# A change to a kernel

A Trainium2 kernel in raw Bass. Each change is traced through the code before it is run; then its result is given, and at the end why.

## The inputs

The reference program's inputs, by name, type and shape:

~~~text
L0_attn_out: float32 [16, 512, 128]
L0_attn_W_write: float32 [128, 128]
L0_attn_W_read: float32 [128, 128]
L0_attn_decay: float32 [2]
L0_attn_log_alpha: float32 [2]
L0_ffn_router_w: float32 [8, 128]
L0_ffn_w1: float32 [8, 256, 128]
L0_ffn_b1: float32 [8, 256]
L0_ffn_w2: float32 [8, 128, 256]
L0_ffn_b2: float32 [8, 128]
L0_c: float32 [16, 128]
L0_wmod: float32 [128, 768]
~~~

## The kernel

This version passes the check below. Parts that the changes do not touch are left out, as marked.

~~~python
from contextlib import ExitStack
import concourse.bass as bass
from concourse import mybir
F32 = mybir.dt.float32
F32R = mybir.dt.float32r
U32 = mybir.dt.uint32
ALU = mybir.AluOpType
ACT = mybir.ActivationFunctionType
P = 128
EPS = 1e-5
GATE_FLOOR = 0.25
E_CONST = 2.718281828459045
SA, CA, GA, SB, CB, GB = range(6)
HALVES = 2
class Batch:
    def __init__(self, pair, k=0):
        self.n = pair * 2 + k
        self.par = k % 2
        self.half = pair + k // 2
    def next(self):
        later = Batch(0, 0)
        later.n, later.par, later.half = self.n + 1, 1 - self.par, self.half + self.par
        return later
def wait(engine, semaphore, value):
    if isinstance(value, int) and value <= 0:
        return
    engine.wait_ge(semaphore, value)
def stand_alone(engine, passed):
    engine.sem_inc(passed, 1)
def adaln_retention_moe(nc, x, w_write, w_read, decay, log_alpha, router_w, w1, b1, w2, b2, c, wmod, out):
    B, T, D = x.shape
    H = decay.shape[0]
    DH = D // H
    E, F = b1.shape
    NC = T // P
    NM = 6
    EH = E * HALVES
    assert D == P and F == HALVES * P and T == 512 and H == 2 and EH == 16 and B % 2 == 0
    LAST = (B - 4) // 2
    PIECES = 4
    EP = E // PIECES
    combine_dram = nc.dram_tensor("combine_rows", [2, NC, E, P], F32, kind="Internal").ap()
    with ExitStack() as ctx:
        def sb(name, shape, dt=F32):
            return ctx.enter_context(nc.sbuf_tensor(name, shape, dt))
        def psum(name, shape):
            return ctx.enter_context(nc.psum_tensor(name, shape, F32))
        def sem(name):
            return ctx.enter_context(nc.semaphore(name))
        ident = sb("ident", [P, P])
        ones = sb("ones", [P, P])
        minus_half = sb("minus_half", [P, 4])
# ... lines 53 to 66 left out
        dtmp = sb("dtmp", [P, 4, 3])
        gelu_warm = sb("gelu_warm", [P, 3])
        loggam = sb("loggam", [P, 3])
        chunk_decay = sb("chunk_decay", [P, 1])
        c_sb = sb("c_sb", [B, P])
# ... lines 72 to 132 left out
        ps_mid = [psum(f"ps_mid{i}", [P, T]) for i in range(2)]
        ps_y = [psum(f"ps_y{i}", [P, T]) for i in range(2)]
        bank0 = psum("bank0", [P, T])
        bank1 = psum("bank1", [P, T])
        bank2 = psum("bank2", [P, T])
        bank3 = psum("bank3", [P, T])
        N_SMALL = 5
        N_DECAY = 1 + 2 * H
# ... lines 141 to 163 left out
        def chunks(ap):
            return ap.rearrange("p (c d) -> p c d", d=P)
# ... lines 166 to 180 left out
        weights_turned = sem("weights_turned")
        weights_hi = sem("weights_hi")
# ... lines 183 to 195 left out
        ln_moments = [sem(f"ln_moments{i}") for i in range(2)]
        scores_masked = sem("scores_masked")
        wk_scaled = sem("wk_scaled")
        updates_masked = sem("updates_masked")
        states_ready = sem("states_ready")
        z_ready = sem("z_ready")
        x1_ready = sem("x1_ready")
        h2_lo_ready = sem("h2_lo_ready")
        logits_copied = sem("logits_copied")
        router_step = sem("router_step")
        dve_passed = sem("dve_passed")
        sp_passed = sem("sp_passed")
        gap_ready = sem("gap_ready")
        hot_scaled = sem("hot_scaled")
        combine_ready = sem("combine_ready")
        g_lo_ready = sem("g_lo_ready")
        y_weighted = sem("y_weighted")
        f_scaled = sem("f_scaled")
        out_ready = sem("out_ready")
        eps_added = [sem(f"eps_added{i}") for i in range(2)]
        rstd_ready = [sem(f"rstd_ready{i}") for i in range(2)]
        normalized = [sem(f"normalized{i}") for i in range(2)]
        pool_passed = sem("pool_passed")
        rk_scaled = sem("rk_scaled")
        ga_h_ready = sem("ga_h_ready")
        gap_exp_ready = sem("gap_exp_ready")
        y_added = sem("y_added")
        ROUTER_STEPS = 7
        START = 12
        PREPARE = ({12: (0,), 13: (1,), 15: (2,)}, {4: (3, 4), 5: (5, 6), 6: (7,)})
        def first(a):
            return isinstance(a.n, int) and a.n == 0
        def blocks_of(q):
            hi, lo = (w1_hi, w1_lo) if q < 4 else (w2_hi, w2_lo)
            es = slice(4 * (q % 4), 4 * (q % 4) + 4)
            return (ps_mid + ps_y)[q % 4], hi[:, es, :], lo[:, es, :]
        def run_slots(engine, slot):
            slot(None, None, Batch(0, 0), None, PREPARE[0])
            slot(None, Batch(0, 0), Batch(0, 1), None, PREPARE[1])
            slot(Batch(0, 0), Batch(0, 1), Batch(0, 2), None)
            for k in (1, 2):
                slot(Batch(0, k), Batch(0, k + 1), Batch(0, k + 2), Batch(0, k - 1))
            with engine.Fori(1, LAST, 1) as pair:
                for k in (1, 2):
                    slot(Batch(pair, k), Batch(pair, k + 1), Batch(pair, k + 2), Batch(pair, k - 1))
            slot(Batch(LAST, 1), Batch(LAST, 2), Batch(LAST, 3), Batch(LAST, 0))
            slot(Batch(LAST, 2), Batch(LAST, 3), None, Batch(LAST, 1))
            slot(Batch(LAST, 3), None, None, Batch(LAST, 2))
            slot(None, None, None, Batch(LAST, 3))
        with nc.Block() as block:
            @block.sync
            def _(sp):
                sp.dma_start(c_sb[:], c).then_inc(s_c, 16)
                sp.dma_start(chunks(x_in[:, 0, :]), x_rows[0]).then_inc(x_loaded[0], 16)
                sp.dma_start(wmod_sb[:], wmod).then_inc(s_wmod, 16)
                sp.dma_start(decay_all[:], decay.partition_broadcast(P)).then_inc(s_decay, 16)
                for h in range(H):
                    rows = slice(h * DH, (h + 1) * DH)
                    sp.dma_start(decay_row[rows, :], decay[h:h + 1].partition_broadcast(DH)).then_inc(s_decay, 16)
                    sp.dma_start(alpha_row[rows, :], log_alpha[h:h + 1].partition_broadcast(DH)).then_inc(s_decay, 16)
                for dst, src in ((ww_sb, w_write), (wr_sb, w_read), (rw_sb, router_w), (b2_sb, b2)):
                    sp.dma_start(dst[:], src).then_inc(s_small, 16)
                sp.dma_start(b1_sb[:], b1.rearrange("e (a f) -> (e a) f", a=HALVES)).then_inc(s_small, 16)
                sp.dma_start(chunks(x_in[:, 1, :]), x_rows[1]).then_inc(x_loaded[1], 16)
                for q in range(4):
                    es = slice(4 * q, 4 * q + 4)
                    sp.dma_start(w1_raw[:, es, :],
                                 w1.rearrange("e (a f) h -> f (e a) h", a=HALVES)[:, es, :]).then_inc(w1_loaded, 16)
                for q in range(4):
                    es = slice(2 * q, 2 * q + 2)
                    sp.dma_start(w2_raw[:, es, :], w2.rearrange("e h f -> h e f")[:, es, :]).then_inc(w2_loaded, 16)
                def hold(semaphore, value):
                    wait(sp, semaphore, value)
                    stand_alone(sp, sp_passed)
                def load_x(a):
                    hold(x1_ready, a.n - 1)
                    sp.dma_start(chunks(x_in[:, a.par, :]), x_rows[a.n]).then_inc(x_loaded[a.par], 16)
                def store(f):
                    hold(out_ready, f.n + 1)
                    sp.dma_start(out_rows[f.n], chunks(out_sb[:, f.par, :])).then_inc(out_stored[f.par], 16)
                def spread_combine(a):
                    hold(combine_copied, a.n + 1)
                    for j in range(PIECES):
                        hold(combine_loaded[a.par][j], 16 * a.half)
                    sp.dma_start(combine_dram[a.par].rearrange("c e t -> (c e) t"),
                                 combine_t[:]).then_inc(combine_stored, 16)
                    hold(combine_stored, 16 * (a.n + 1))
                    hold(y_weighted, E * (a.n - 1))
                    for j in range(PIECES):
                        es = slice(j * EP, (j + 1) * EP)
                        sp.dma_start(combine_all[:, a.par, :, es, :],
                                     combine_dram[a.par, :, es, :].partition_broadcast(P)).then_inc(
                                         combine_loaded[a.par][j], 16)
                def slot(b, late, early, f, prepare={}):
                    if f is not None:
                        store(f)
                    if isinstance(late, Batch) and early is not None and not (isinstance(early.n, int) and early.n == B - 1):
                        load_x(early.next())
                    if late is not None:
                        spread_combine(late)
                run_slots(sp, slot)
                for i in range(2):
                    sp.wait_ge(out_stored[i], 16 * (B // 2))
            @block.tensor
            def _(pe):
                mm, turn = nc.tensor.matmul, nc.tensor.transpose
                def w1_block(m, k):
                    if k == 0:
                        if first(m):
                            pe.wait_ge(weights_lo, 8)
                        pe.wait_ge(h2_hi_ready, m.n + 1)
                        pe.wait_ge(h2_lo_ready, m.n + 1)
                    wait(pe, g_hi_ready, EH * m.n + k - 1)
                    dst = ps_mid[k % 2][:]
                    mm(dst, w1_hi[:, k, :], h2_hi[:, m.par, :], start=True, stop=False)
                    mm(dst, w1_hi[:, k, :], h2_lo[:, m.par, :], start=False, stop=False)
                    mm(dst, w1_lo[:, k, :], h2_hi[:, m.par, :], start=False, stop=True).then_inc(mid_ready, 1)
                def w2_block(b, k):
                    e = k // 2
                    if k % 2 == 0:
                        wait(pe, y_weighted, E * b.n + e - 1)
                    pe.wait_ge(g_lo_ready, EH * b.n + k + 1)
                    dst = ps_y[e % 2][:]
                    mm(dst, w2_hi[:, k, :], g_hi[:, k % 4, :], start=(k % 2 == 0), stop=False)
                    mm(dst, w2_hi[:, k, :], g_lo[:, k % 4, :], start=False, stop=False)
                    mm(dst, w2_lo[:, k, :], g_hi[:, k % 4, :], start=False, stop=(k % 2 == 1)).then_inc(y_parts, 1)
                def turn_four(dst, src, done):
                    for i in range(NC):
                        last = turn(dst[:, i * P:(i + 1) * P], src[:, i * P:(i + 1) * P], ident[:])
                    last.then_inc(done, 1)
                def turn_xhat(a):
                    pe.wait_ge(normalized[0], a.n + 1)
                    wait(pe, z_ready, a.n)
                    turn_four(bank0, xhat[:, 0, :], xhat_turned)
                def turn_ffn(f, late):
                    pe.wait_ge(f_scaled, f.n + 1)
                    if late is not None:
                        pe.wait_ge(values_copied, late.n + 1)
                    else:
                        pe.wait_ge(logits_copied, B)
                    turn_four(bank1, f_t, ffn_turned)
                def scores(a):
                    pe.wait_ge(h_ready, a.n + 1)
                    if first(a):
                        pe.wait_ge(small_ready, 1)
                    wait(pe, h2_hi_ready, a.n)
                    wait(pe, reads_copied, a.n)
                    for i in range(NC):
                        for h in range(H):
                            rows = slice(h * DH, (h + 1) * DH)
                            last = mm([bank2, bank3][h][:, i * P:(i + 1) * P], h_t[rows, i * P:(i + 1) * P],
                                      h_t[rows, i * P + 1:(i + 1) * P + 1], start=True, stop=True)
                    last.then_inc(scores_ready, 1)
                    for i in range(NC - 1):
                        last = turn(bank0[:, i * P:(i + 1) * P], h_t[:, i * P:(i + 1) * P], ident[:])
                    last.then_inc(wk_turned, 1)
                def values(a):
                    wait(pe, logits_copied, a.n)
                    for i in range(NC):
                        last = mm(bank1[:, i * P:(i + 1) * P], h_t[:, i * P + 1:(i + 1) * P + 1], wwt[:],
                                  start=True, stop=True)
                    last.then_inc(values_ready, 1)
                def updates(a):
                    pe.wait_ge(wk_scaled, a.n + 1)
                    pe.wait_ge(values_copied, a.n + 1)
                    pe.wait_ge(scores_masked, a.n + 1)
                    for i in range(NC - 1):
                        last = mm(bank2[:, i * P:(i + 1) * P], wk_g[:, i * P:(i + 1) * P], v_sb[:, i * P:(i + 1) * P],
                                  start=True, stop=True)
                    last.then_inc(updates_ready, 1)
                def reads(a):
                    pe.wait_ge(states_ready, 2 * (a.n + 1))
                    wait(pe, combine_copied, a.n)
                    pe.wait_ge(rk_scaled, a.n + 1)
                    for i in range(NC):
                        cols = slice(i * P, (i + 1) * P)
                        if i:
                            mm(bank3[:, cols], state[:, i - 1, :], rk_g[:, (i - 1) * P:i * P], start=True, stop=False)
                        for h in range(H):
                            last = mm(bank3[h * DH:(h + 1) * DH, cols], v_sb[:, i * P + h * DH:i * P + (h + 1) * DH],
                                      kept[:, h, cols], start=(i == 0), stop=True)
                    last.then_inc(reads_ready, 1)
                def mix(a):
                    pe.wait_ge(reads_copied, a.n + 1)
                    mm(bank0[:], wrt[:], r_t[:], start=True, stop=True).then_inc(mixed_ready, 1)
                def turn_z(a):
                    pe.wait_ge(z_ready, a.n + 1)
                    wait(pe, out_ready, a.n - 1)
                    turn_four(bank1, z_t, z_turned)
                def turn_xhat2(a):
                    pe.wait_ge(normalized[1], a.n + 1)
                    turn_four(bank2, xhat[:, 1, :], xhat2_turned)
                def router(a):
                    pe.wait_ge(h2_ready, a.n + 1)
                    for i in range(NC):
                        last = mm(bank1[:, i * E:(i + 1) * E], h2[:, i * P:(i + 1) * P], rwt[:], start=True, stop=True)
                    last.then_inc(logits_ready, 1)
                def turn_combine(a, early):
                    pe.wait_ge(combine_ready, a.n + 1)
                    if early is not None:
                        pe.wait_ge(scores_masked, early.n + 1)
                    turn(bank3[0:NC * E, 0:P], combine[:].rearrange("p c e -> p (c e)"),
                         ident[:]).then_inc(combine_turned, 1)
                def turn_weights(q):
                    bank, _, _ = blocks_of(q)
                    pe.wait_ge(w1_loaded if q < 4 else w2_loaded, 64)
                    wait(pe, weights_lo, q - 3)
                    for j in range(4):
                        eh = 4 * (q % 4) + j
                        src = w1_raw[:, eh, :] if q < 4 else w2_raw[:, eh // 2, (eh % 2) * P:(eh % 2 + 1) * P]
                        last = turn(bank[:, j * P:(j + 1) * P], src, ident[:])
                    last.then_inc(weights_turned, 1)
                early_parts = {10: turn_xhat, 12: scores, 13: values}
                late_parts = {1: reads, 2: mix, 4: turn_z, 9: turn_xhat2, 11: router}
                def slot(b, late, early, f, prepare={}):
                    for k in range(EH):
                        if b is not None and k + 2 < EH:
                            w1_block(b, k + 2)
                        elif late is not None and b is not None and k + 2 >= EH:
                            w1_block(late, k + 2 - EH)
                        elif late is not None and b is None and k == START:
                            w1_block(late, 0)
                            w1_block(late, 1)
                        if late is not None and k in late_parts:
                            late_parts[k](late)
                        if early is not None and k in early_parts:
                            early_parts[k](early)
                        for q in prepare.get(k, ()):
                            turn_weights(q)
                        if late is not None and k == 14:
                            turn_combine(late, early)
                        if f is not None and k == 3:
                            turn_ffn(f, late)
                        if b is not None:
                            w2_block(b, k)
                        if early is not None and k == 15:
                            updates(early)
                pe.wait_ge(s_pool, 2)
                pe.wait_ge(silu_ready, 1)
                nc.tensor.transpose(bank3[:, NM * B:(NM + 1) * B], silu_c[:, 3, :], ident[0:B, 0:B]).then_inc(s_turn, 1)
                pe.wait_ge(s_wmod, 16)
                pe.wait_ge(silu_copied, 1)
                for j in range(NM):
                    last = nc.tensor.matmul(bank3[:, j * B:(j + 1) * B], wmod_sb[:, j * P:(j + 1) * P], silu_ct[:],
                                            start=True, stop=True)
                last.then_inc(s_turn, 1)
                pe.wait_ge(s_small, 16 * N_SMALL)
                nc.tensor.transpose(bank2[:, 0:P], ww_sb[:], ident[:])
                nc.tensor.transpose(bank2[:, P:2 * P], wr_sb[:], ident[:])
                nc.tensor.transpose(bank2[:, 256:256 + E], rw_sb[:], ident[0:E, 0:E])
                nc.tensor.transpose(bank2[:, 272:272 + EH], b1_sb[:], ident[0:EH, 0:EH])
                nc.tensor.transpose(bank2[:, 288:288 + E], b2_sb[:], ident[0:E, 0:E]).then_inc(s_turn, 1)
                run_slots(pe, slot)
            @block.scalar
            def _(act):
                def hidden(m, k):
                    s = EH * m.n + k
                    act.wait_ge(mid_ready, s + 1)
                    wait(act, g_lo_ready, s - 3)
                    nc.scalar.activation(g[:, k % 4, :], ps_mid[k % 2][:], ACT.Gelu,
                                         bias=b1t[:, k:k + 1]).then_inc(g_ready, 1)
                    wait(act, y_parts, s - 3)
                    nc.scalar.activation(g_hi[:, k % 4, :], ps_mid[k % 2][:], ACT.Gelu,
                                         bias=b1t[:, k:k + 1]).then_inc(g_hi_ready, 1)
                def modulated_h(a):
                    act.wait_ge(xhat_turned, a.n + 1)
                    act.wait_ge(cur_ready, a.n + 1)
                    wait(act, values_ready, a.n)
                    wait(act, rk_scaled, a.n)
                    wait(act, ga_h_ready, a.n)
                    nc.scalar.activation(h_t[:, 1:1 + T], bank0[:], ACT.Identity, bias=cur[:, a.par, SA:SA + 1],
                                         scale=cur[:, a.par, CA:CA + 1]).then_inc(h_ready, 1)
                    if first(a):
                        decay_powers()
                def decay_powers():
                    act.wait_ge(log_gamma_ready, 1)
                    act.wait_ge(lag_clipped, 1)
                    for h in range(H):
                        nc.scalar.activation(mask[:, h, :], lag[:], ACT.Exp, scale=loggam[:, h:h + 1]).then_inc(mask_powers, 1)
                    act.wait_ge(s_pool, 4)
                    for h in range(H):
                        nc.scalar.activation(wk_decay[:, :, h * DH:(h + 1) * DH],
                                             back[:].rearrange("p (a b) -> p a b", a=3), ACT.Exp,
                                             scale=loggam[:, h:h + 1])
                    nc.scalar.activation(rk_decay[:], steps[:], ACT.Exp, scale=loggam[:, H:H + 1])
                    nc.scalar.activation(chunk_decay[:], loggam[:, H:H + 1], ACT.Exp,
                                         scale=float(P)).then_inc(powers_ready, 1)
                def copy_values(a):
                    act.wait_ge(values_ready, a.n + 1)
                    wait(act, reads_ready, a.n)
                    nc.scalar.activation(v_sb[:], bank1[:], ACT.Copy).then_inc(values_copied, 1)
                def copy_reads(a):
                    act.wait_ge(reads_ready, a.n + 1)
                    wait(act, mixed_ready, a.n)
                    nc.scalar.activation(r_t[:], bank3[:], ACT.Copy).then_inc(reads_copied, 1)
                def modulated_h2(a):
                    act.wait_ge(xhat2_turned, a.n + 1)
                    wait(act, logits_ready, a.n)
                    wait(act, h2_lo_ready, a.n)
                    bias, scale = cur[:, a.par, SB:SB + 1], cur[:, a.par, CB:CB + 1]
                    nc.scalar.activation(h2[:], bank2[:], ACT.Identity, bias=bias, scale=scale).then_inc(h2_ready, 1)
                    wait(act, mid_ready, EH * (a.n - 1))
                    nc.scalar.activation(h2_hi[:, a.par, :], bank2[:], ACT.Identity, bias=bias,
                                         scale=scale).then_inc(h2_hi_ready, 1)
                def copy_combine(a):
                    act.wait_ge(combine_turned, a.n + 1)
                    wait(act, combine_stored, 16 * a.n)
                    nc.scalar.activation(combine_t[:], bank3[0:NC * E, 0:P], ACT.Copy).then_inc(combine_copied, 1)
                def weights_high(q):
                    bank, hi, _ = blocks_of(q)
                    act.wait_ge(weights_turned, q + 1)
                    nc.scalar.activation(hi, chunks(bank[:]), ACT.Copy).then_inc(weights_hi, 1)
                early_parts = {10: modulated_h, 13: copy_values}
                late_parts = {1: copy_reads, 9: modulated_h2, 14: copy_combine}
                def slot(b, late, early, f, prepare={}):
                    for k in range(EH):
                        if b is not None and k + 2 < EH:
                            hidden(b, k + 2)
                        elif late is not None and b is not None and k + 2 >= EH:
                            hidden(late, k + 2 - EH)
                        elif late is not None and b is None and k == START:
                            nc.scalar.activation(gelu_warm[:], loggam[:], ACT.Gelu)
                            hidden(late, 0)
                            hidden(late, 1)
                        if late is not None and k in late_parts:
                            late_parts[k](late)
                        if early is not None and k in early_parts:
                            early_parts[k](early)
                        for q in prepare.get(k, ()):
                            weights_high(q)
                act.wait_ge(s_c, 16)
                nc.scalar.activation(silu_c[:, 0, :], c_sb[:], ACT.Exp, scale=-1.0).then_inc(exp_c_ready, 1)
                act.wait_ge(s_decay, 16 * N_DECAY)
                nc.scalar.activation(dtmp[:, 0, 0:H], decay_all[:], ACT.Exp, scale=-1.0)
                nc.scalar.activation(dtmp[:, 0, H:H + 1], decay_row[:], ACT.Exp, scale=-1.0)
                nc.scalar.activation(alpha_row[:], alpha_row[:], ACT.Exp).then_inc(exp_decay_ready, 1)
                act.wait_ge(gamma_ready, 1)
                nc.scalar.activation(loggam[:], dtmp[:, 2, :], ACT.Ln).then_inc(log_gamma_ready, 1)
                run_slots(act, slot)
            @block.vector
            def _(dve):
                tt, ts, stt = nc.vector.tensor_tensor, nc.vector.tensor_scalar, nc.vector.scalar_tensor_tensor
                def split(m, k):
                    s = EH * m.n + k
                    dve.wait_ge(g_hi_ready, s + 1)
                    wait(dve, y_parts, s - 3)
                    tt(g_lo[:, k % 4, :], g[:, k % 4, :], g_hi[:, k % 4, :].bitcast(F32),
                       ALU.subtract).then_inc(g_lo_ready, 1)
                def weigh(b, e):
                    dve.wait_ge(y_parts, EH * b.n + 2 * e + 2)
                    if e % EP == 0:
                        dve.wait_ge(combine_loaded[b.par][e // EP], 16 * (b.half + 1))
                    wait(dve, y_added, (E - 1) * b.n + {0: -1, 1: 0, 2: 1}.get(e, e - 2))
                    stt(out=chunks(y_w[:, e % 2, :]), in0=chunks(ps_y[e % 2][:]), scalar=b2t[:, e:e + 1],
                        in1=combine_all[:, b.par, :, e, :], op0=ALU.add, op1=ALU.mult).then_inc(y_weighted, 1)
                def statistics(a, which, src):
                    for i in range(NC):
                        last = nc.vector.bn_stats(stats[:, which, i, :], src[:, i * P:(i + 1) * P])
                    last.then_inc(ln_stats[which], 1)
                def aggregate(a, which):
                    dve.wait_ge(ln_stats[which], a.n + 1)
                    wait(dve, normalized[which], a.n)
                    stand_alone(dve, dve_passed)
                    for i in range(NC):
                        last = nc.vector.bn_aggr(moments[:, which, i, :], stats[:, which, i, :])
                    last.then_inc(ln_moments[which], 1)
                def start(a):
                    dve.wait_ge(x_loaded[a.par], 16 * (a.half + 1))
                    statistics(a, 0, x_in[:, a.par, :])
                    aggregate(a, 0)
                def pick_modulation(a):
                    if first(a):
                        modulation()
                    wait(dve, z_ready, a.n - 1)
                    nc.vector.tensor_copy(cur[:, a.par, :], mods[:, a.n, :]).then_inc(cur_ready, 1)
                    if first(a):
                        small_weights()
                def mask_scores(a):
                    dve.wait_ge(scores_ready, a.n + 1)
                    if first(a):
                        dve.wait_ge(s_mask, H)
                        dve.wait_ge(powers_ready, 1)
                    wait(dve, reads_ready, a.n)
                    tt(kept[:, 0, :], bank2[:], mask[:, 0, :], ALU.mult)
                    tt(kept[:, 1, :], bank3[:], mask[:, 1, :], ALU.mult).then_inc(scores_masked, 1)
                def scale_wk(a):
                    dve.wait_ge(wk_turned, a.n + 1)
                    wait(dve, updates_ready, a.n)
                    tt(chunks(wk_g[:]), chunks(bank0[:, 0:3 * P]), wk_decay[:], ALU.mult).then_inc(wk_scaled, 1)
                def states(a):
                    dve.wait_ge(updates_ready, a.n + 1)
                    wait(dve, reads_ready, a.n)
                    tt(state[:], chunks(bank2[:, 0:3 * P]), same_head[:], ALU.mult).then_inc(updates_masked, 1)
                    dve.wait_ge(updates_masked, a.n + 1)
                    for i in (1, 2):
                        stt(out=state[:, i, :], in0=state[:, i - 1, :], scalar=chunk_decay[:], in1=state[:, i, :],
                            op0=ALU.mult, op1=ALU.add).then_inc(states_ready, 1)
                        dve.wait_ge(states_ready, 2 * a.n + i)
                def gate_mixed(a):
                    dve.wait_ge(mixed_ready, a.n + 1)
                    dve.wait_ge(ga_h_ready, a.n + 1)
                    wait(dve, z_turned, a.n)
                    stt(out=z_t[:], in0=bank0[:], scalar=cur[:, a.par, GA:GA + 1], in1=ga_h[:], op0=ALU.mult,
                        op1=ALU.add).then_inc(z_ready, 1)
                def residual(a):
                    dve.wait_ge(z_turned, a.n + 1)
                    tt(x1[:, a.par, :], x_in[:, a.par, :], bank1[:], ALU.add).then_inc(x1_ready, 1)
                    dve.wait_ge(x1_ready, a.n + 1)
                    statistics(a, 1, x1[:, a.par, :])
                def aggregate_x1(a):
                    aggregate(a, 1)
# ... lines 607 to 619 left out
                def route_indices(a):
                    done = ROUTER_STEPS * a.n
                    for i in range(NC):
                        last = nc.vector.max_index(top_idx[:, i, :], top_val[:, i, :], logits[:, i, :])
                    last.then_inc(router_step, 1)
                    dve.wait_ge(router_step, done + 2)
                    nc.vector.tensor_copy(top_f[:], top_idx[:, :, 0:2]).then_inc(router_step, 1)
                    dve.wait_ge(router_step, done + 3)
                    for j in range(2):
                        last = tt(hot[:, j, :, :], expert_ids[:], top_f[:, :, j:j + 1].to_broadcast([P, NC, E]), ALU.is_equal)
                    last.then_inc(router_step, 1)
# ... lines 631 to 646 left out
                def scale_ffn(f):
                    dve.wait_ge(y_added, (E - 1) * (f.n + 1))
                    ts(f_t[:], y_sum[:], mods[:, f.n, GB:GB + 1], None, ALU.mult).then_inc(f_scaled, 1)
                def finish(f):
                    dve.wait_ge(ffn_turned, f.n + 1)
                    wait(dve, out_stored[f.par], 16 * f.half)
                    tt(out_sb[:, f.par, :], x1[:, f.par, :], bank1[:], ALU.add).then_inc(out_ready, 1)
                def modulation():
                    dve.wait_ge(s_turn, 2)
                    nc.vector.tensor_copy(mods[:].rearrange("p b j -> p j b"),
                                          bank3[:, 0:NM * B].rearrange("p (j b) -> p j b", j=NM)).then_inc(s_dve0, 1)
                    dve.wait_ge(s_dve0, 5)
                    for j in (CA, CB):
# ... lines 660 to 662 left out
                        nc.vector.tensor_scalar(gate_tmp[:, i, 0, :], mods[:, :, j], -1.0, None, ALU.mult)
                        last = nc.vector.tensor_scalar(gate_tmp[:, i, 1, :], mods[:, :, j], 0.0, 2.0, ALU.is_ge, ALU.mult)
                    last.then_inc(s_dve0, 1)
                    dve.wait_ge(s_dve0, 6)
                    for i, j in gates:
                        last = nc.vector.tensor_tensor(gate_tmp[:, i, 2, :], gate_tmp[:, i, 0, :], mods[:, :, j], ALU.max)
                    last.then_inc(s_dve0, 1)
                    dve.wait_ge(s_dve0, 7)
                    for i, j in gates:
                        last = nc.vector.tensor_scalar(gate_tmp[:, i, 3, :], gate_tmp[:, i, 2, :], GATE_FLOOR, None, ALU.max)
                    last.then_inc(s_dve0, 1)
                    dve.wait_ge(s_dve0, 8)
                    for i, j in gates:
                        last = nc.vector.scalar_tensor_tensor(out=mods[:, :, j], in0=gate_tmp[:, i, 1, :], scalar=-1.0,
                                                              in1=gate_tmp[:, i, 3, :], op0=ALU.add, op1=ALU.mult)
                    last.then_inc(s_dve0, 1)
                    dve.wait_ge(s_dve0, 9)
                def small_weights():
                    dve.wait_ge(s_turn, 3)
                    nc.vector.tensor_copy(wwt[:], bank2[:, 0:P])
                    nc.vector.tensor_scalar(wrt[:], bank2[:, P:2 * P], alpha_row[:], None, ALU.mult)
                    nc.vector.tensor_copy(rwt[:], bank2[:, 256:256 + E])
                    nc.vector.tensor_copy(b1t[:], bank2[:, 272:272 + EH])
                    nc.vector.tensor_copy(b2t[:], bank2[:, 288:288 + E]).then_inc(small_ready, 1)
                def weights_low(q):
                    bank, hi, lo = blocks_of(q)
                    dve.wait_ge(weights_hi, q + 1)
                    tt(lo, chunks(bank[:]), hi.bitcast(F32), ALU.subtract).then_inc(weights_lo, 1)
                early_parts = {1: start, 9: pick_modulation, 13: mask_scores, 14: scale_wk, 15: states}
                late_parts = {2: gate_mixed, 4: residual, 5: aggregate_x1, 11: route, 12: route_indices, 13: route_end}
                def slot(b, late, early, f, prepare={}):
                    for k in range(EH):
                        if b is not None and k + 1 < EH:
                            split(b, k + 1)
                        elif late is not None and k + 1 == EH:
                            split(late, 0)
                        if f is not None and k == 0:
                            weigh(f, E - 1)
                        if b is not None and k % 2 == 0 and k:
                            weigh(b, k // 2 - 1)
                        if f is not None and k == 2:
                            scale_ffn(f)
                        if late is not None and k in late_parts:
                            late_parts[k](late)
                        if early is not None and k in early_parts and not (k == 1 and first(early)):
                            early_parts[k](early)
                        if f is not None and k == 3:
                            finish(f)
                        for q in prepare.get(k, ()):
                            weights_low(q)
                nc.vector.memset(h_t[:, 0:1], 0.0)
                nc.vector.memset(same_head[:], 0.0).then_inc(s_dve0, 1)
                dve.wait_ge(s_dve0, 1)
                for h in range(H):
                    nc.vector.memset(same_head[h * DH:(h + 1) * DH, :, h * DH:(h + 1) * DH], 1.0)
                dve.wait_ge(exp_c_ready, 1)
                nc.vector.tensor_scalar(silu_c[:, 1, :], silu_c[:, 0, :], 1.0, None, ALU.add).then_inc(s_dve0, 1)
                dve.wait_ge(s_dve0, 2)
                nc.vector.reciprocal(silu_c[:, 2, :], silu_c[:, 1, :]).then_inc(s_dve0, 1)
                dve.wait_ge(s_dve0, 3)
                nc.vector.tensor_tensor(silu_c[:, 3, :], silu_c[:, 2, :], c_sb[:], ALU.mult).then_inc(silu_ready, 1)
                start(Batch(0, 0))
                dve.wait_ge(s_turn, 1)
                nc.vector.tensor_copy(silu_ct[:], bank3[:, NM * B:(NM + 1) * B]).then_inc(silu_copied, 1)
                dve.wait_ge(exp_decay_ready, 1)
                nc.vector.tensor_scalar(dtmp[:, 1, :], dtmp[:, 0, :], 1.0, None, ALU.add).then_inc(s_dve0, 1)
# ... lines 729 to 731 left out
                nc.vector.tensor_scalar(lag[:], lag[:], 0.0, None, ALU.max).then_inc(lag_clipped, 1)
                run_slots(dve, slot)
            @block.gpsimd
            def _(pool):
# ... lines 736 to 751 left out
                def split_h2(a):
                    pool.wait_ge(h2_hi_ready, a.n + 1)
                    wait(pool, mid_ready, EH * (a.n - 1))
                    nc.gpsimd.tensor_tensor(h2_lo[:, a.par, :], h2[:], h2_hi[:, a.par, :].bitcast(F32),
                                            ALU.subtract).then_inc(h2_lo_ready, 1)
                def triangle():
                    for h in range(H):
                        pool.wait_ge(mask_powers, h + 1)
                        nc.gpsimd.affine_select(out=mask[:, h, :], in_=mask[:, h, :], compare_op=ALU.is_gt, fill=0.0,
                                                base=0, pattern=[[0, NC], [1, P]], channel_multiplier=-1).then_inc(s_mask, 1)
                def scale_h(a):
                    pool.wait_ge(h_ready, a.n + 1)
                    if first(a):
                        triangle()
                        pool.wait_ge(powers_ready, 1)
                    wait(pool, reads_ready, a.n)
                    wait(pool, z_ready, a.n)
                    nc.gpsimd.tensor_tensor(rk_g[:], h_t[:, 1 + P:1 + T], rk_decay[:], ALU.mult).then_inc(rk_scaled, 1)
                    nc.gpsimd.tensor_scalar(ga_h[:], h_t[:, 1:1 + T], cur[:, a.par, GA:GA + 1], 0.0, ALU.mult,
                                            ALU.add).then_inc(ga_h_ready, 1)
                def exp_gap(a):
                    pool.wait_ge(gap_ready, a.n + 1)
                    wait(pool, combine_ready, a.n)
                    nc.gpsimd.tensor_tensor(gap_exp[:], e_base[:], gap[:], ALU.pow).then_inc(gap_exp_ready, 1)
                def add_y(b, e):
                    n = (E - 1) * b.n + e
                    pool.wait_ge(y_weighted, E * b.n + e + 1)
                    if e == 1:
                        wait(pool, f_scaled, b.n)
                        nc.gpsimd.tensor_tensor(y_sum[:], y_w[:, 0, :], y_w[:, 1, :], ALU.add).then_inc(y_added, 1)
                    else:
                        pool.wait_ge(y_added, n - 1)
                        nc.gpsimd.tensor_tensor(y_sum[:], y_sum[:], y_w[:, e % 2, :], ALU.add).then_inc(y_added, 1)
                def slot(b, late, early, f, prepare={}):
                    for k in range(EH):
                        if f is not None and k == 0:
                            add_y(f, E - 1)
                        if b is not None and k % 2 == 0 and k >= 4:
                            add_y(b, k // 2 - 1)
                        if early is not None and k == 1:
                            normalize(early, 0, x_in[:, early.par, :], xhat_turned)
                        if late is not None and k == 5:
                            normalize(late, 1, x1[:, late.par, :], xhat2_turned)
                        if late is not None and k == 9:
                            split_h2(late)
                        if late is not None and k == 11:
                            exp_gap(late)
                        if early is not None and k == 11:
                            scale_h(early)
                nc.gpsimd.memset(ones[:], 1.0).then_inc(s_pool, 1)
                nc.gpsimd.memset(minus_half[:], -0.5)
                nc.gpsimd.memset(eps_tile[:], EPS)
                nc.gpsimd.memset(zeros[:], 0.0)
                nc.gpsimd.memset(e_base[:], E_CONST)
                pool.wait_ge(s_pool, 1)
                nc.gpsimd.affine_select(out=ident[:], in_=ones[:], compare_op=ALU.is_equal, fill=0.0, base=0,
                                        pattern=[[-1, P]], channel_multiplier=1).then_inc(s_pool, 1)
                nc.gpsimd.iota(lag[:], pattern=[[0, NC], [1, P]], base=-1, channel_multiplier=-1,
                               allow_small_or_imprecise_dtypes=True).then_inc(s_pool, 1)
                nc.gpsimd.iota(steps[:], pattern=[[0, 3], [1, P]], base=0, channel_multiplier=0,
                               allow_small_or_imprecise_dtypes=True)
                nc.gpsimd.iota(back[:], pattern=[[0, 3 * DH]], base=P - 1, channel_multiplier=-1,
                               allow_small_or_imprecise_dtypes=True)
                nc.gpsimd.iota(expert_ids[:], pattern=[[0, NC], [1, E]], base=0, channel_multiplier=0,
                               allow_small_or_imprecise_dtypes=True).then_inc(s_pool, 1)
                pool.wait_ge(s_pool, 4)
                run_slots(pool, slot)
_INS = ["L0_attn_out", "L0_attn_W_write", "L0_attn_W_read", "L0_attn_decay", "L0_attn_log_alpha",
        "L0_ffn_router_w", "L0_ffn_w1", "L0_ffn_b1", "L0_ffn_w2", "L0_ffn_b2", "L0_c", "L0_wmod"]
def kernel(**inputs):
# ... lines 822 to 826 left out
    for name in _INS:
        a = np.ascontiguousarray(inputs[name])
        arrays[f"in_{name}"] = a
        args.append(nc.dram_tensor(f"in_{name}", a.shape, mybir.dt.from_np(a.dtype), kind="ExternalInput").ap())
    shape = inputs["L0_attn_out"].shape
    out = nc.dram_tensor("out_0", shape, F32, kind="ExternalOutput").ap()
# ... lines 833 to 836 left out
~~~

## The check

Each version is built for the chip and then run in the instruction-level simulator with its race detector on. The run must end, and the outputs must be finite and agree with the reference within bounds. A version can fail by a data race, a semaphore race, a deadlock, NaN or inf, wrong values, a read of memory that it has not written, or a refusal by the build. The simulator fills memory that was never written with NaN and refuses most reads of bytes that still belong to an earlier tile.

## Change 1, to the kernel above

~~~diff
--- before.py
+++ after.py
@@ -223,6 +223,8 @@
         ROUTER_STEPS = 7
         START = 12
         PREPARE = ({12: (0,), 13: (1,), 15: (2,)}, {4: (3, 4), 5: (5, 6), 6: (7,)})
+        BUSY_FIRST, BUSY_MODULATION = 8, 4
+        BUSY = ({13: 0, 15: 4}, {1: 6, 2: 5, 6: 8, 11: 4})
         def first(a):
             return isinstance(a.n, int) and a.n == 0
         def blocks_of(q):
@@ -230,8 +232,8 @@
             es = slice(4 * (q % 4), 4 * (q % 4) + 4)
             return (ps_mid + ps_y)[q % 4], hi[:, es, :], lo[:, es, :]
         def run_slots(engine, slot):
-            slot(None, None, Batch(0, 0), None, PREPARE[0])
-            slot(None, Batch(0, 0), Batch(0, 1), None, PREPARE[1])
+            slot(None, None, Batch(0, 0), None, PREPARE[0], BUSY[0])
+            slot(None, Batch(0, 0), Batch(0, 1), None, PREPARE[1], BUSY[1])
             slot(Batch(0, 0), Batch(0, 1), Batch(0, 2), None)
             for k in (1, 2):
                 slot(Batch(0, k), Batch(0, k + 1), Batch(0, k + 2), Batch(0, k - 1))
@@ -286,7 +288,7 @@
                         sp.dma_start(combine_all[:, a.par, :, es, :],
                                      combine_dram[a.par, :, es, :].partition_broadcast(P)).then_inc(
                                          combine_loaded[a.par][j], 16)
-                def slot(b, late, early, f, prepare={}):
+                def slot(b, late, early, f, prepare={}, busy={}):
                     if f is not None:
                         store(f)
                     if isinstance(late, Batch) and early is not None and not (isinstance(early.n, int) and early.n == B - 1):
@@ -319,6 +321,9 @@
                     mm(dst, w2_hi[:, k, :], g_hi[:, k % 4, :], start=(k % 2 == 0), stop=False)
                     mm(dst, w2_hi[:, k, :], g_lo[:, k % 4, :], start=False, stop=False)
                     mm(dst, w2_lo[:, k, :], g_hi[:, k % 4, :], start=False, stop=(k % 2 == 1)).then_inc(y_parts, 1)
+                def keep_busy(n):
+                    for _ in range(n):
+                        mm(ps_y[1][:, 0:P], ident[:], ident[:], start=True, stop=True)
                 def turn_four(dst, src, done):
                     for i in range(NC):
                         last = turn(dst[:, i * P:(i + 1) * P], src[:, i * P:(i + 1) * P], ident[:])
@@ -407,7 +412,7 @@
                     last.then_inc(weights_turned, 1)
                 early_parts = {10: turn_xhat, 12: scores, 13: values}
                 late_parts = {1: reads, 2: mix, 4: turn_z, 9: turn_xhat2, 11: router}
-                def slot(b, late, early, f, prepare={}):
+                def slot(b, late, early, f, prepare={}, busy={}):
                     for k in range(EH):
                         if b is not None and k + 2 < EH:
                             w1_block(b, k + 2)
@@ -422,6 +427,7 @@
                             early_parts[k](early)
                         for q in prepare.get(k, ()):
                             turn_weights(q)
+                        keep_busy(busy.get(k, 0))
                         if late is not None and k == 14:
                             turn_combine(late, early)
                         if f is not None and k == 3:
@@ -431,6 +437,7 @@
                         if early is not None and k == 15:
                             updates(early)
                 pe.wait_ge(s_pool, 2)
+                keep_busy(BUSY_FIRST)
                 pe.wait_ge(silu_ready, 1)
                 nc.tensor.transpose(bank3[:, NM * B:(NM + 1) * B], silu_c[:, 3, :], ident[0:B, 0:B]).then_inc(s_turn, 1)
                 pe.wait_ge(s_wmod, 16)
@@ -439,6 +446,7 @@
                     last = nc.tensor.matmul(bank3[:, j * B:(j + 1) * B], wmod_sb[:, j * P:(j + 1) * P], silu_ct[:],
                                             start=True, stop=True)
                 last.then_inc(s_turn, 1)
+                keep_busy(BUSY_MODULATION)
                 pe.wait_ge(s_small, 16 * N_SMALL)
                 nc.tensor.transpose(bank2[:, 0:P], ww_sb[:], ident[:])
                 nc.tensor.transpose(bank2[:, P:2 * P], wr_sb[:], ident[:])
@@ -488,6 +496,8 @@
                     act.wait_ge(reads_ready, a.n + 1)
                     wait(act, mixed_ready, a.n)
                     nc.scalar.activation(r_t[:], bank3[:], ACT.Copy).then_inc(reads_copied, 1)
+                    if first(a):
+                        load_gelu()
                 def modulated_h2(a):
                     act.wait_ge(xhat2_turned, a.n + 1)
                     wait(act, logits_ready, a.n)
@@ -497,6 +507,8 @@
                     wait(act, mid_ready, EH * (a.n - 1))
                     nc.scalar.activation(h2_hi[:, a.par, :], bank2[:], ACT.Identity, bias=bias,
                                          scale=scale).then_inc(h2_hi_ready, 1)
+                def load_gelu():
+                    nc.scalar.activation(gelu_warm[:], loggam[:], ACT.Gelu)
                 def copy_combine(a):
                     act.wait_ge(combine_turned, a.n + 1)
                     wait(act, combine_stored, 16 * a.n)
@@ -507,14 +519,13 @@
                     nc.scalar.activation(hi, chunks(bank[:]), ACT.Copy).then_inc(weights_hi, 1)
                 early_parts = {10: modulated_h, 13: copy_values}
                 late_parts = {1: copy_reads, 9: modulated_h2, 14: copy_combine}
-                def slot(b, late, early, f, prepare={}):
+                def slot(b, late, early, f, prepare={}, busy={}):
                     for k in range(EH):
                         if b is not None and k + 2 < EH:
                             hidden(b, k + 2)
                         elif late is not None and b is not None and k + 2 >= EH:
                             hidden(late, k + 2 - EH)
                         elif late is not None and b is None and k == START:
-                            nc.scalar.activation(gelu_warm[:], loggam[:], ACT.Gelu)
                             hidden(late, 0)
                             hidden(late, 1)
                         if late is not None and k in late_parts:
@@ -690,7 +701,7 @@
                     tt(lo, chunks(bank[:]), hi.bitcast(F32), ALU.subtract).then_inc(weights_lo, 1)
                 early_parts = {1: start, 9: pick_modulation, 13: mask_scores, 14: scale_wk, 15: states}
                 late_parts = {2: gate_mixed, 4: residual, 5: aggregate_x1, 11: route, 12: route_indices, 13: route_end}
-                def slot(b, late, early, f, prepare={}):
+                def slot(b, late, early, f, prepare={}, busy={}):
                     for k in range(EH):
                         if b is not None and k + 1 < EH:
                             split(b, k + 1)
@@ -782,7 +793,7 @@
                     else:
                         pool.wait_ge(y_added, n - 1)
                         nc.gpsimd.tensor_tensor(y_sum[:], y_sum[:], y_w[:, e % 2, :], ALU.add).then_inc(y_added, 1)
-                def slot(b, late, early, f, prepare={}):
+                def slot(b, late, early, f, prepare={}, busy={}):
                     for k in range(EH):
                         if f is not None and k == 0:
                             add_y(f, E - 1)
~~~

### Trace

1. The diff, hunk by hunk.
 - Constants: `BUSY_FIRST, BUSY_MODULATION = 8, 4`, and `BUSY` with counts by k: first slot `{13: 0, 15: 4}`, second slot `{1: 6, 2: 5, 6: 8, 11: 4}`.
 - `run_slots`: the first two calls pass a sixth argument.
 - Slot signatures on sync, tensor, scalar, vector and gpsimd gain `busy={}`.
 - TensorE: `keep_busy(n)` issues n matmuls into `ps_y[1][:, 0:P]` from `ident`, with no wait and no increment. It is called inside the slot after the `turn_weights` loop, after `pe.wait_ge(s_pool, 2)`, and after the modulation matmuls.
 - ScalarE: the Gelu warm-up moves from k == 12 of the second slot into `copy_reads` at k = 1, through `load_gelu`. It touches `gelu_warm` and `loggam`.

2. Signatures. Does each of the five engines accept six arguments? `run_slots` passes `PREPARE[0], BUSY[0]` by position, and all five `slot` definitions end in `prepare={}, busy={}`. Only the TensorE slot reads `busy`. The later calls use the defaults, so `busy.get(k, 0)` is 0 there. Closed.

3. Operands of `keep_busy`. `ident` is [128, 128] F32 in SBUF and the output is 128 fp32 columns, 512 bytes of one 2 KiB bank, in PSUM. That is legal for TensorE. Who writes `ident` first? The gpsimd `affine_select` increments `s_pool` to 2, and `pe.wait_ge(s_pool, 2)` stands before the first call. Closed by that line.

4. The Gelu move. `copy_reads` runs for `late`, and `first(a)` holds only for batch 0, so `load_gelu` is issued once, at k = 1 of the second slot. `loggam` is written by the Ln activation with `.then_inc(log_gamma_ready, 1)`. ScalarE waits `act.wait_ge(log_gamma_ready, 1)` in `decay_powers`, at k = 10 of the first slot, so the read follows. `gelu_warm` has no reader in the printed lines. No increment moved, and `reads_copied` is still raised by the copy before it. `load_gelu` is defined later in the same body than `copy_reads`, but both are bound before `run_slots(act, slot)` is called. Closed.

5. Who else uses `ps_y[1]` early? `blocks_of(q)` takes `(ps_mid + ps_y)[q % 4]`: q = 0 and 4 use `ps_mid[0]`, 1 and 5 `ps_mid[1]`, 2 and 6 `ps_y[0]`, 3 and 7 `ps_y[1]`. So the spare bank of the busy matmuls is also the bank of blocks 3 and 7. Each block is written by `turn_weights`, read by ScalarE in `weights_high`, then read by VectorE in `weights_low`. The busy matmuls must not fall between the write and these two reads.

6. Calls before the second slot. The 8 after `s_pool`, the 4 after modulation, and the 4 at k = 15 of the first slot: `PREPARE[0]` is `{12: (0,), 13: (1,), 15: (2,)}`, so blocks 0, 1, 2 have been turned into `ps_mid[0]`, `ps_mid[1]` and `ps_y[0]`. Nothing has read or written `ps_y[1]` apart from these matmuls. No other engine is in that bank. Harmless.

7. Second slot, k = 1 (6 matmuls) and k = 2 (5). `PREPARE[1]` starts at k = 4, so `ps_y[1]` still holds only identity products. At k = 4 `turn_weights(3)` writes all four 128-column pieces of the bank; it follows on the same engine, where the Trainium skill's PSUM page says matmuls start and complete in program order, so PSUM writes land in issue order. Block 3 is therefore intact when `weights_turned` reaches 4. Closed for these two calls.

8. Second slot, k = 6: `PREPARE[1][6] = (7,)` and `BUSY[1][6] = 8`. TensorE's order is
 `for q in prepare.get(k, ()): turn_weights(q)`
 `keep_busy(busy.get(k, 0))`.
 In `turn_weights(7)`: `pe.wait_ge(w2_loaded, 64)`, then `wait(pe, weights_lo, 4)`. The latter means VectorE has finished `weights_low(3)`, so block 3 is no longer needed. Four transposes, eh = 12..15, fill `ps_y[1]` columns 0..511, and `last.then_inc(weights_turned, 1)` brings it to 8.

 Next, with nothing between, come 8 matmuls into `ps_y[1][:, 0:128]`. Is there a wait after the transposes? `keep_busy` has only the `mm` line. None.

 On ScalarE, `weights_high(7)` does `act.wait_ge(weights_turned, 8)` and reads `chunks(bank[:])`, the whole bank, into `w2_hi`. That wait is met by the last transpose, so from that moment the ScalarE read and the 8 TensorE writes are both free to run. Nothing orders them: the matmuls do not wait on `weights_hi` and the activation does not wait on the matmuls.

9. Does the suspicion survive any indirect order? For the matmuls to come after the reads, a wait that covers the reads, such as one on `weights_hi` or `weights_lo` of 8, would have to stand before them on TensorE, and step 8 found none after the transposes. The first wait for that count is in `w1_block`, `pe.wait_ge(weights_lo, 8)`, reached at k = 12. For the reads to come after the matmuls, they would need an increment issued behind them; `weights_turned` is raised ahead of them. So the two are unordered on every schedule. The Trainium skill's PSUM page warns that two engines touching one bank and quadrant at once raise a collision even on disjoint columns, and here columns 0..127 are the same bytes. In the value sense, the block eh = 12 of `w2_hi` would become identity where the matmuls land first, and `w2_lo` would be formed from the same spoiled bank.

10. VectorE at the same place: `weights_low(7)` waits `weights_hi` of 8 and reads the same bank. The matmuls are unordered with it too.

11. Second slot, k = 11, 4 matmuls after `router`. `router` waits `h2_ready`, which ScalarE raises after `weights_high(7)` in its program order. But `weights_low(7)` is VectorE work at k = 6. TensorE's waits after its own k = 6 are `normalized[1]` and `normalized[0]`, fed by VectorE moments from k = 5 and k = 1, both before `weights_low(7)`, and `h2_ready`. The `cur_ready` wait for batch 1 sits in `modulated_h`, after `modulated_h2`. So no printed line orders the k = 11 matmuls behind that VectorE read either. A second, less likely overlap; the parts of `normalize` left out are not needed for the first one.

12. Later use of `ps_y[1]`: `w2_block(0, 2)` starts with `start=True` in the third slot, in TensorE order after all busy matmuls. Not affected. No wait or increment was lost, so no hang follows.

13. Weighing. First met is the k = 6 place: TensorE rewrites `ps_y[1]` columns 0..127 right after signalling that block 7 is ready, while ScalarE reads the bank, certain to be unordered on every schedule. The race detector should report this before any wrong value is compared. Wrong `w2` values are the consequence, ranked behind it; the k = 11 overlap with `weights_low(7)` is third. The forecast is a data race on a PSUM bank.

Verdict before the run: it fails with a data race (chance of passing: 3 in 100).

### Result

The version failed with a data race.

~~~text
PsumBankConflict: PSUM bank conflict (core 0): Activation READ(ps_y1) and the earlier PE WRITE(ps_y1) both use PSUM bank 3, partitions 0-31, and nothing orders them: the earlier instruction is PE instruction #117 and engine Activation is only synchronized with PE instructions through #109.
Prior Instruction I-452 :  PE Matmult out=[dt.float32@ps_y1_set:[[512, 128], [1, 128]]] in=[dt.float32@ident_set:[[128, 128], [1, 128]], dt.float32@ident_set:[[128, 128], [1, 128]]] start_tensor_calc=True stop_tensor_calc=True tile_size=(128, 128) tile_position=(0, 0) 
Current Instruction I-2250 : ACT Activation wait:S[weights_turned]>=8 out=[dt.float32r@w2_hi_set+1536:[[2048, 128], [1, 512]]] in=[dt.float32@ps_y1_set:[[512, 128], [1, 512]], 0, 1, 0] func=ActivationFunctionType.Copy  update:S[weights_hi]++1
~~~

## Trying a fix

Steps 8 and 9 found it: #109 is the last transpose of block 7, which raises `weights_turned` to 8, and #117 is the eighth busy matmul into `ps_y1`, unordered with Activation I-2250. Step 11's k = 11 matmuls against `weights_low(7)` are mended too.

~~~diff
--- before.py
+++ after.py
@@ -426,7 +426,9 @@
                         if early is not None and k in early_parts:
                             early_parts[k](early)
+                        if late is not None and k in busy:
+                            wait(pe, weights_lo, {6: 4, 11: 8}.get(k, 0))
+                        keep_busy(busy.get(k, 0))
                         for q in prepare.get(k, ()):
                             turn_weights(q)
-                        keep_busy(busy.get(k, 0))
                         if late is not None and k == 14:
                             turn_combine(late, early)
~~~

At k = 6 the busy matmuls follow both reads of block 3 and precede the transposes of block 7, so `weights_turned` of 8 covers them. At k = 11 `weights_lo` of 8 covers both reads of block 7. VectorE reaches `weights_low(7)` without needing anything TensorE issues after k = 6, so no deadlock should follow. All eight busy counts stay. The remaining risk is a fault in the unprinted parts that the first report hid. Chance of passing: 93 in 100.

The patched version passed the check.

The run confirms that the reordered bursts and both waits pass together; neither wait was tested alone, and the patched version was not run on a chip. The patch cures the fault. At k = 6 the added wait repeats the one in `turn_weights(7)`. Given up is filler after block 7's transposes, before `turn_xhat2`. At k = 11 four matmuls now wait for `weights_low(7)`; `w1_block` needs the same count at k = 12.

## Why change 1 failed

An increment does not cover what its engine issues after it; the message's "nothing orders them" and the code give this rule. Before the change, TensorE's next write to `ps_y[1]` after block 7 was in `w2_block`, behind `pe.wait_ge(weights_lo, 8)`.

On a chip the result could be wrong (not run): the PSUM page gives `PSUM_COLLISION` and mostly wrong reads for this pairing, and the matmuls overwrite columns still to be read.

The trace in hindsight. The cause was reached, and step 8 decided it. Step 11 is false in its list "TensorE's waits after its own k = 6 are `normalized[1]` and `normalized[0]`... and `h2_ready`": `turn_xhat` also has `wait(pe, z_ready, a.n)`, here `z_ready` >= 1, raised by `gate_mixed` at k = 2, so the finding stands. Step 11 sets aside left-out parts of `normalize`, on which its second overlap partly rests; no run shows that overlap. The patched version excludes it by waiting for `weights_lo` of 8 at k = 11. The result settles the ScalarE read of step 9; the VectorE read of step 10 is not named by the message.

To carry over. When filler matmuls are added to a shared PSUM bank, check in the engine's issue order whether they follow a write that has already been signalled, and, if they do, whether a wait that covers all of that write's readers stands before them.
